# Moving the final add of the softplus step from VectorE to GpSimd in the first pipelined stage

A Trainium2 kernel in raw Bass, reviewed for correctness before it was run.

## The reference

~~~python
import numpy as np
import jax
import jax.numpy as jnp
def _softmax(x, axis=-1):
    return jax.nn.softmax(x, axis=axis)
def _gelu(x):
    return jax.nn.gelu(x, approximate=True)
def _silu(x):
    return jax.nn.silu(x)
def _sigmoid(x):
    return jax.nn.sigmoid(x)
def _layernorm(x, axis=-1, eps=1e-05):
    m = jnp.mean(x, axis=axis, keepdims=True)
    v = jnp.var(x, axis=axis, keepdims=True)
    return (x - m) / jnp.sqrt(v + eps)
def _scatter_add(tgt, idx, src, axis=0):
    return tgt.at[idx].add(src)
def _segment_sum(src, seg, n):
    return jax.ops.segment_sum(src, seg, n)
kernel_name = 'mk_early_fusion_d1_tok_img512_r4_073b1d'
def setup_inputs(seed: int=0):
    np.random.seed(seed)
    _w = jnp.asarray
    def _rec_inputs():
        import jax
        import jax.numpy as jnp
        _rk = jax.random.key(seed)
        x = -0.000178447 + 0.99995 * jax.random.normal(jax.random.fold_in(_rk, 1), (16, 3, 176, 208), jnp.float32)
        txt = -0.051393 + 1.14128 * jax.random.normal(jax.random.fold_in(_rk, 2), (16, 128, 128), jnp.float32)
        return (x, txt)
    x, txt = _rec_inputs()
    def _L0_tok_setup():
        import jax, jax.numpy as jnp
        import numpy as np
        P1, P2, C = (16, 16, 3)
        PW, PH = (176 // P1, 208 // P2)
        key = jax.random.key(seed)
        k1, k2, k3, k4, k5 = jax.random.split(key, 5)
        B, D = (64, 128)
        patch_dim = P1 * P2 * C
        return {'x': jax.random.normal(k1, (B, C, PW * P1, PH * P2), dtype=jnp.float32), 'W': jax.random.normal(k2, (D, patch_dim), dtype=jnp.float32) * 0.02, 'b': jax.random.normal(k3, (D,), dtype=jnp.float32) * 0.02, 'cls_token': jax.random.uniform(k4, (1, 1, D), dtype=jnp.float32), 'pos_emb': jax.random.normal(k5, (1, PW * PH + 1, 1), dtype=jnp.float32)}
    _L0_tok_all = _L0_tok_setup()
    _L0_tok_in = {k: v for k, v in _L0_tok_all.items() if k in ('W', 'b', 'cls_token', 'pos_emb')}
    del _L0_tok_all
    def _L0_attn_setup():
        import jax, jax.numpy as jnp
        import numpy as np
        B, T, DM = (2, 256, 128)
        DS, K = (16, 4)
        DI = DM * 2
        def _pscan(a, b):
            s = jnp.exp(jnp.cumsum(jnp.log(jnp.clip(a, 1e-06)), axis=1))
            return s * jnp.cumsum(b / (s + 1e-08), axis=1)
        def _forward(x, in_w, in_b, conv_w, conv_b, xp_w, xp_b, dt_w, dt_b, A_log, D_skip, out_w, out_b, ln_g, ln_b):
            res = x
            xz = x @ in_w.T + in_b
            x_, z = (xz[..., :DI], xz[..., DI:])
            xc = jax.lax.conv_general_dilated(x_.transpose(0, 2, 1), conv_w, window_strides=(1,), padding=[(K - 1, 0)], feature_group_count=DI, dimension_numbers=('NCH', 'OIH', 'NCH'))
            x_ = (xc + conv_b[None, :, None]).transpose(0, 2, 1)
            x_ = x_ * jax.nn.sigmoid(x_)
            bcd = x_ @ xp_w.T + xp_b
            B_s = bcd[..., :DS]
            C_s = bcd[..., DS:2 * DS]
            dt = jax.nn.softplus(bcd[..., 2 * DS:] @ dt_w.T + dt_b)
            A = -jnp.exp(A_log)
            dA = jnp.exp(dt[..., None] * A)
            dB = dt[..., None] * B_s[:, :, None, :]
            h = _pscan(dA, dB * x_[..., None])
            y = jnp.sum(h * C_s[:, :, None, :], axis=-1) + D_skip * x_
            o = y * (z * jax.nn.sigmoid(z)) @ out_w.T + out_b + res
            mu = jnp.mean(o, axis=-1, keepdims=True)
            var = jnp.mean(jnp.square(o - mu), axis=-1, keepdims=True)
            return (o - mu) / jnp.sqrt(var + 1e-05) * ln_g + ln_b
        key = jax.random.key(seed)
        ks = jax.random.split(key, 16)
        s = 0.02
        inp = {'x': jax.random.normal(ks[0], (B, T, DM), jnp.float32), 'in_w': jax.random.normal(ks[1], (2 * DI, DM), jnp.float32) * s, 'in_b': jnp.zeros((2 * DI,), jnp.float32), 'conv_w': jax.random.normal(ks[2], (DI, 1, K), jnp.float32) * s, 'conv_b': jnp.zeros((DI,), jnp.float32), 'xp_w': jax.random.normal(ks[3], (2 * DS + DI, DI), jnp.float32) * s, 'xp_b': jnp.zeros((2 * DS + DI,), jnp.float32), 'dt_w': jax.random.normal(ks[4], (DI, DI), jnp.float32) * s, 'dt_b': jnp.zeros((DI,), jnp.float32), 'A_log': jnp.log(jnp.broadcast_to(jnp.arange(1, DS + 1, dtype=jnp.float32)[None, :], (DI, DS))), 'D_skip': jnp.ones((DI,), jnp.float32), 'out_w': jax.random.normal(ks[5], (DM, DI), jnp.float32) * s, 'out_b': jnp.zeros((DM,), jnp.float32), 'ln_g': jnp.ones((DM,), jnp.float32), 'ln_b': jnp.zeros((DM,), jnp.float32)}
        return inp
    _L0_attn_all = _L0_attn_setup()
    _L0_attn_in = {k: v for k, v in _L0_attn_all.items() if k in ('in_w', 'in_b', 'conv_w', 'conv_b', 'xp_w', 'xp_b', 'dt_w', 'dt_b', 'A_log', 'D_skip', 'out_w', 'out_b', 'ln_g', 'ln_b')}
    del _L0_attn_all
    def _L0_ffn_setup():
        import jax, jax.numpy as jnp
        import numpy as np
        B, T, D = (4, 2048, 128)
        E, F, CAP = (8, 512, 1024)
        key = jax.random.key(seed)
        ks = jax.random.split(key, 6)
        s = 0.02
        return {'x': jax.random.normal(ks[0], (B, T, D), dtype=jnp.float32), 'Wr': jax.random.normal(ks[1], (D, E), dtype=jnp.float32) * s, 'W1': jax.random.normal(ks[2], (E, D, F), dtype=jnp.float32) * s, 'b1': jax.random.normal(ks[3], (E, F), dtype=jnp.float32) * s, 'W2': jax.random.normal(ks[4], (E, F, D), dtype=jnp.float32) * s, 'b2': jax.random.normal(ks[5], (E, D), dtype=jnp.float32) * s}
    _L0_ffn_all = _L0_ffn_setup()
    _L0_ffn_in = {k: v for k, v in _L0_ffn_all.items() if k in ('Wr', 'W1', 'b1', 'W2', 'b2')}
    del _L0_ffn_all
    return {'x': x, 'txt': txt, 'L0_tok_W': _L0_tok_in['W'], 'L0_tok_b': _L0_tok_in['b'], 'L0_tok_cls_token': _L0_tok_in['cls_token'], 'L0_tok_pos_emb': _L0_tok_in['pos_emb'], 'L0_attn_in_w': _L0_attn_in['in_w'], 'L0_attn_in_b': _L0_attn_in['in_b'], 'L0_attn_conv_w': _L0_attn_in['conv_w'], 'L0_attn_conv_b': _L0_attn_in['conv_b'], 'L0_attn_xp_w': _L0_attn_in['xp_w'], 'L0_attn_xp_b': _L0_attn_in['xp_b'], 'L0_attn_dt_w': _L0_attn_in['dt_w'], 'L0_attn_dt_b': _L0_attn_in['dt_b'], 'L0_attn_A_log': _L0_attn_in['A_log'], 'L0_attn_D_skip': _L0_attn_in['D_skip'], 'L0_attn_out_w': _L0_attn_in['out_w'], 'L0_attn_out_b': _L0_attn_in['out_b'], 'L0_attn_ln_g': _L0_attn_in['ln_g'], 'L0_attn_ln_b': _L0_attn_in['ln_b'], 'L0_ffn_Wr': _L0_ffn_in['Wr'], 'L0_ffn_W1': _L0_ffn_in['W1'], 'L0_ffn_b1': _L0_ffn_in['b1'], 'L0_ffn_W2': _L0_ffn_in['W2'], 'L0_ffn_b2': _L0_ffn_in['b2']}
def reference(x, txt, L0_tok_W, L0_tok_b, L0_tok_cls_token, L0_tok_pos_emb, L0_attn_in_w, L0_attn_in_b, L0_attn_conv_w, L0_attn_conv_b, L0_attn_xp_w, L0_attn_xp_b, L0_attn_dt_w, L0_attn_dt_b, L0_attn_A_log, L0_attn_D_skip, L0_attn_out_w, L0_attn_out_b, L0_attn_ln_g, L0_attn_ln_b, L0_ffn_Wr, L0_ffn_W1, L0_ffn_b1, L0_ffn_W2, L0_ffn_b2):
    import jax
    import jax.numpy as jnp
    def _L0_tok_ref(x, W, b, cls_token, pos_emb):
        import jax, jax.numpy as jnp
        import numpy as np
        P1, P2, C = (16, 16, 3)
        PW, PH = (176 // P1, 208 // P2)
        B = x.shape[0]
        patches = x.reshape(B, C, PW, P1, PH, P2)
        patches = patches.transpose(0, 2, 4, 3, 5, 1).reshape(B, PW * PH, P1 * P2 * C)
        proj = jnp.einsum('bnp,dp->bnd', patches, W) + b
        cls = jnp.broadcast_to(cls_token, (B, 1, cls_token.shape[-1]))
        out = jnp.concatenate([cls, proj], axis=1) + pos_emb
        return out
    def _L0_attn_ref(x, in_w, in_b, conv_w, conv_b, xp_w, xp_b, dt_w, dt_b, A_log, D_skip, out_w, out_b, ln_g, ln_b):
        import jax, jax.numpy as jnp
        import numpy as np
        B, T, DM = (2, 256, 128)
        DS, K = (16, 4)
        DI = DM * 2
        def _pscan(a, b):
            s = jnp.exp(jnp.cumsum(jnp.log(jnp.clip(a, 1e-06)), axis=1))
            return s * jnp.cumsum(b / (s + 1e-08), axis=1)
        def _forward(x, in_w, in_b, conv_w, conv_b, xp_w, xp_b, dt_w, dt_b, A_log, D_skip, out_w, out_b, ln_g, ln_b):
            res = x
            xz = x @ in_w.T + in_b
            x_, z = (xz[..., :DI], xz[..., DI:])
            xc = jax.lax.conv_general_dilated(x_.transpose(0, 2, 1), conv_w, window_strides=(1,), padding=[(K - 1, 0)], feature_group_count=DI, dimension_numbers=('NCH', 'OIH', 'NCH'))
            x_ = (xc + conv_b[None, :, None]).transpose(0, 2, 1)
            x_ = x_ * jax.nn.sigmoid(x_)
            bcd = x_ @ xp_w.T + xp_b
            B_s = bcd[..., :DS]
            C_s = bcd[..., DS:2 * DS]
            dt = jax.nn.softplus(bcd[..., 2 * DS:] @ dt_w.T + dt_b)
            A = -jnp.exp(A_log)
            dA = jnp.exp(dt[..., None] * A)
            dB = dt[..., None] * B_s[:, :, None, :]
            h = _pscan(dA, dB * x_[..., None])
            y = jnp.sum(h * C_s[:, :, None, :], axis=-1) + D_skip * x_
            o = y * (z * jax.nn.sigmoid(z)) @ out_w.T + out_b + res
            mu = jnp.mean(o, axis=-1, keepdims=True)
            var = jnp.mean(jnp.square(o - mu), axis=-1, keepdims=True)
            return (o - mu) / jnp.sqrt(var + 1e-05) * ln_g + ln_b
        return _forward(x, in_w, in_b, conv_w, conv_b, xp_w, xp_b, dt_w, dt_b, A_log, D_skip, out_w, out_b, ln_g, ln_b)
    def _L0_ffn_ref(x, Wr, W1, b1, W2, b2):
        import jax, jax.numpy as jnp
        import numpy as np
        B, T, D = (4, 2048, 128)
        E, F, CAP = (8, 512, 1024)
        Bb, Tt, Dd = x.shape
        N = Bb * Tt
        C = min(CAP, N)
        x_flat = x.reshape(N, Dd)
        logits = x_flat @ Wr
        probs = jax.nn.softmax(logits, axis=0)
        vals, idx = jax.lax.top_k(probs.T, C)
        selected = x_flat[idx]
        h = jax.nn.gelu(jnp.einsum('ecd,edf->ecf', selected, W1) + b1[:, None, :], approximate=False)
        out_e = jnp.einsum('ecf,efd->ecd', h, W2) + b2[:, None, :]
        weighted = vals[..., None] * out_e
        output = jnp.zeros_like(x_flat).at[idx.reshape(-1)].add(weighted.reshape(-1, Dd))
        return output.reshape(Bb, Tt, Dd)
    h = _L0_tok_ref(x, L0_tok_W, L0_tok_b, L0_tok_cls_token, L0_tok_pos_emb)
    h = jnp.concatenate([h, txt], axis=1)
    h = h + _L0_attn_ref(_layernorm(h, axis=-1), L0_attn_in_w, L0_attn_in_b, L0_attn_conv_w, L0_attn_conv_b, L0_attn_xp_w, L0_attn_xp_b, L0_attn_dt_w, L0_attn_dt_b, L0_attn_A_log, L0_attn_D_skip, L0_attn_out_w, L0_attn_out_b, L0_attn_ln_g, L0_attn_ln_b)
    h = h + _L0_ffn_ref(_layernorm(h, axis=-1), L0_ffn_Wr, L0_ffn_W1, L0_ffn_b1, L0_ffn_W2, L0_ffn_b2)
    return h
_drawn_inputs = setup_inputs
def setup_inputs(seed=0):
    import zlib
    import numpy as np
    out = dict(_drawn_inputs(seed))
    spreads = {'L0_attn_in_b': (0.0, 0.8),
     'L0_attn_conv_b': (0.0, 0.8),
     'L0_attn_xp_b': (0.0, 0.8),
     'L0_attn_dt_b': (0.0, 0.8),
     'L0_attn_D_skip': (1.0, 0.6),
     'L0_attn_out_b': (0.0, 0.497),
     'L0_attn_ln_g': (1.0, 0.2),
     'L0_attn_ln_b': (0.0, 0.1)}
    factors = {'L0_tok_b': 2.779,
     'L0_attn_in_w': 8.0,
     'L0_attn_conv_w': 8.0,
     'L0_attn_xp_w': 8.0,
     'L0_attn_dt_w': 8.0,
     'L0_attn_A_log': 8.0,
     'L0_attn_out_w': 8.0,
     'L0_ffn_Wr': 64.0,
     'L0_ffn_W1': 64.0,
     'L0_ffn_b1': 64.0,
     'L0_ffn_W2': 61.273,
     'L0_ffn_b2': 64.0}
    for name, (base, spread) in spreads.items():
        noise = np.random.default_rng([zlib.crc32(name.encode()), seed]).standard_normal(out[name].shape)
        drawn = base * np.exp(spread * noise) if base else spread * noise
        out[name] = jnp.asarray(drawn.astype(out[name].dtype))
    for name, factor in factors.items():
        out[name] = (out[name] * factor).astype(out[name].dtype)
    return out
~~~

## The kernel before

This version passed the check below.

Parts that the change does not touch are left out, as marked.

~~~python
from contextlib import ExitStack
import concourse.bass as bass
from concourse import mybir
ALU = mybir.AluOpType
ACT = mybir.ActivationFunctionType
AX = mybir.AxisListType
F32 = mybir.dt.float32
BF16 = mybir.dt.bfloat16
I32 = mybir.dt.int32
P = 128
B = 16
NPATCH = 143
TI = NPATCH + 1
T = TI + 128
KT = 6
NH = 2
NS = 16
KC = 4
E = 8
FT = 4
CAP = 1024
UNIT = 512
UNITS = E * CAP // UNIT
TPU = UNIT // P
NG = B * T // UNIT
SETS = 6
LOG_FLOOR = -13.815510557964274
LOG_EPS_HALF = 9.210340371976184
SERIES_BELOW = 1.0 / 128
KB = -(-T // P)
NBITS = 30
WAYS = 4
NSTEP = NBITS // 2
S_GONE = -104.0
RANGES = [(0, 16, 16), (16, 48, 8), (64, T - 64, 2)]
V_INB, V_CB, V_DTIN, V_DTB, V_D, V_OUTB, V_LNG, V_LNB, V_EPS, V_LE, V_B1 = 0, 4, 6, 8, 10, 12, 13, 14, 15, 16, 17
NV = V_B1 + E * FT
# ... lines 38 to 43 left out
def skewed(eng, head, tail):
# ... lines 45 to 55 left out
    tail(B - 1, 1, False)
def pipelined(eng, *steps):
    lag = max(g for _, g in steps)
    start = lag + 2 + lag % 2
# ... lines 60 to 69 left out
    for i in range(B, B + lag):
        turn(i)
def freed(eng, sem, b, back, per=1):
    if not isinstance(b, int):
        eng.wait_ge(sem, b * per + (1 - back) * per)
# ... lines 75 to 78 left out
def build_program(nc, patches, txt, tokw, tok_rows, tok_cols, vecs, inw, convw, xpw, xprow, xpb, dtw, alog, outw, wr,
                  w1, w2, b2, ident_c, sel_c, group_c, below_c, mean_c, steps_c, iota_c, place_c, out):
    h_save = nc.dram_tensor("h_save", [P, B, T], F32, kind="Internal").ap()
    x_rows = nc.dram_tensor("x_rows", [B * T, P], F32, kind="Internal").ap()
    with ExitStack() as ctx:
        def sb(name, shape, dt=F32):
            return ctx.enter_context(nc.sbuf_tensor(name, shape, dt))
        def sem(name):
            return ctx.enter_context(nc.semaphore(name))
        bank = [ctx.enter_context(nc.psum_tensor(f"bank{i}", [P, 512], F32)) for i in range(8)]
        WORK = 10952
# ... lines 90 to 92 left out
        xs = sb("xs", [P, B, NH, T])
        dt = sb("dt", [P, B, NH, T])
        dtx = sb("dtx", [P, B, NH, T])
        bc = sb("bc", [96, B, T], BF16)
# ... lines 97 to 126 left out
        hT = view(work, 0, B, T)
        oT = dt[:, :, :, :].rearrange("p b h t -> p (b h t)")[:, 0:B * T].rearrange("p (b t) -> p b t", b=B)
        class Scratch:
            def __init__(self, off=B * T):
# ... lines 131 to 141 left out
        def row(arr, b):
            return arr[:, bass.ds(b, 1), :].rearrange("p o t -> p (o t)")
        def both(arr, b):
            return arr[:, bass.ds(b, 1), :, :].rearrange("p o h t -> p (o h) t")
        stage_done = [sem(f"stage{k}_done") for k in range(3)]
# ... lines 147 to 149 left out
        passed = sem("passed")
        def apart(eng):
            eng.sem_inc(passed, 1)
        block = ctx.enter_context(nc.Block())
        class Norm:
# ... lines 155 to 159 left out
            def pe_mean(self, b, s):
                pe = nc.tensor
                pe.wait_ge(self.src_ok, b + 1)
                freed(pe, self.turn[0].cent, b, self.turn[1])
                pe.matmul(bank[5][:, 0:T], meanm[:, :], row(self.src, b), start=True, stop=True).then_inc(self.mean, 1)
            def pe_var(self, b, s):
                pe = nc.tensor
                pe.wait_ge(self.sq, b + 1)
                freed(pe, self.turn[0].log, b, self.turn[1])
                pe.matmul(bank[6][:, 0:T], meanm[:, :], self.sqb[s], start=True, stop=True).then_inc(self.var, 1)
            def act_square(self, b, s):
                act = nc.scalar
                act.wait_ge(self.cent, b + 1)
                freed(act, self.var, b, 2)
                act.activation(self.sqb[s], row(self.dst, b), ACT.Square).then_inc(self.sq, 1)
            def act_rstd(self, b, s):
# ... lines 176 to 179 left out
                act.wait_ge(self.log, b + 1)
                freed(act, self.out, b, 2)
                act.activation(self.rsb[s], self.logb[s], ACT.Exp, scale=-0.5).then_inc(self.rstd, 1)
            def dve_center(self, b, s):
                dve = nc.vector
                dve.wait_ge(self.mean, b + 1)
                dve.tensor_tensor(row(self.dst, b), row(self.src, b), bank[5][:, 0:T], ALU.subtract).then_inc(
                    self.cent, 1)
            def dve_scale(self, b, s):
                dve = nc.vector
                dve.wait_ge(self.rstd, b + 1)
# ... lines 191 to 193 left out
            sem(n) for n in ("consts_in", "late_in", "tok_mm", "tok_ev", "in_mm", "in_ev", "conv_tap", "conv_ok",
                             "c_exp", "c_log", "c_sig", "x_ok", "pads_ok", "nvec_ok", "negA_exp", "negA_ok",
                             "h_saved"))
        batch_in = [sem(f"batch_in{s}") for s in range(2)]
        m = Scratch()
        pat = [view(first, i * KT * TI, KT, TI) for i in range(2)]
        tokw_s = view(first, 2 * KT * TI, KT, P)
        dlog = [view(first, 2 * KT * TI + KT * P + i * NH * T, NH, T) for i in range(2)]
        tokr_s = m.take(P, rows=3)
        tokc_s = m.take(TI, rows=3)
        xpad = m.two(NH, T + KC - 1)
        norm_in = Norm("norm_in", hT, xn, tok_ev, m)
        EARLY = [(vec[:, :], vecs), (tokw_s, tokw), (tokr_s, tok_rows), (tokc_s, tok_cols), (meanm[:, :], mean_c),
                 (inw_s[:, :], inw), (convw_s[:, :], convw)]
        LATE = [(ident[:, :], ident_c), (xpw_s[:, :, :], xpw), (xprow_s[:, :, :], xprow), (xpb_s[:, :], xpb), (dtw_s[:, :, :], dtw),
                (negA[:, :, :], alog), (outw_s[:, :, :], outw), (wr_s[:, :], wr), (sel[:, :, :], sel_c), (group[:, :], group_c), (below[:, :], below_c),
                (steps[:, :, :], steps_c), (lowx[:, :], iota_c)]
        (w_mm, w_ev, bias_ok, xp_mm, bcf_ev, dt_mm, dt_abs, dt_exp, dt_log, dt_relu, dt_ser, dt_mask, dt_sel, dt_ok,
         dtx_ok, bc_rest, bc_q, bc_mid, bc_low, y_ok) = (sem(n) for n in (
             "w_mm", "w_ev", "bias_ok", "xp_mm", "bcf_ev", "dt_mm", "dt_abs", "dt_exp", "dt_log", "dt_relu",
             "dt_ser", "dt_mask", "dt_sel", "dt_ok", "dtx_ok", "bc_rest", "bc_q", "bc_mid", "bc_low", "y_ok"))
        drel = m.two(NH, T)
        dser, dmask = m.take(NH, T), m.take(NH, T, dtype=I32)
        bcf, bcr = m.two(T, rows=32), m.take(T, rows=32)
        bcq = m.two(T, rows=32, dtype=BF16)
        def steps_pe(pe):
            def setup():
                pe.wait_ge(late_in, 16 * len(LATE))
                for a in range(NH):
                    for k in range(NH):
                        mm = nc.tensor.matmul(bank[(4, 7)[a]][:, 0:NH * P], xprow_s[:, k, a * P:(a + 1) * P],
                                              dtw_s[:, k, :], start=(k == 0), stop=(k == NH - 1))
                    mm.then_inc(w_mm, 1)
                for h in range(NH):
                    for k in range(NH):
                        mm = nc.tensor.matmul(bank[1][:, h:h + 1], dtw_s[:, k, h * P:(h + 1) * P],
                                              vec[:, V_DTIN + k:V_DTIN + k + 1], start=(k == 0), stop=(k == NH - 1))
                mm.then_inc(w_mm, 1)
                pe.wait_ge(w_ev, NH)
                pe.wait_ge(bias_ok, 1)
            def rows(b, s):
                freed(pe, bcf_ev, b, 1)
                apart(pe)
                for k in range(NH):
                    mm = nc.tensor.matmul(bank[1][0:32, 0:T], xpw_s[:, k, :], both(xs, b)[:, k, :],
                                          start=(k == 0), stop=(k == NH - 1))
                mm.then_inc(xp_mm, 1)
            def steps(b, s):
                if isinstance(b, int) and b == 0:
                    setup()
                pe.wait_ge(x_ok, b + 1)
                freed(pe, dt_relu, b, 1, NH)
                for h in range(NH):
                    for k in range(NH):
                        mm = nc.tensor.matmul(bank[(4, 7)[h]][:, 0:T], wdt[:, k, h * P:(h + 1) * P],
                                              both(xs, b)[:, k, :], start=(k == 0), stop=(k == NH - 1))
                mm.then_inc(dt_mm, 1)
            return steps, rows
        def steps_act(act):
            def setup(b, s):
                if not (isinstance(b, int) and b == 0):
                    return
                act.wait_ge(late_in, 16 * len(LATE))
                nc.scalar.activation(negA[:, :, :], negA[:, :, :], ACT.Exp).then_inc(negA_exp, 1)
                for a in range(NH):
                    act.wait_ge(w_mm, a + 1)
                    nc.scalar.copy(wdt[:, a, :], bank[(4, 7)[a]][:, 0:NH * P]).then_inc(w_ev, 1)
                act.wait_ge(bias_ok, 1)
            def sp_a(b, s):
                act.wait_ge(dt_mm, b + 1)
                apart(act)
                for h in range(NH):
                    a = nc.scalar.activation(both(dt, b)[:, h, :], bank[(4, 7)[h]][:, 0:T], ACT.Abs,
                                             bias=dt_bias[:, h:h + 1])
                a.then_inc(dt_abs, 1)
            def sp_e(b, s):
                act.wait_ge(dt_abs, b + 1)
                apart(act)
                nc.scalar.activation(both(dt, b), both(dt, b), ACT.Exp, scale=-1.0).then_inc(dt_exp, 1)
            def sp_l(b, s):
                act.wait_ge(dt_exp, b + 1)
                freed(act, dt_ok, b, 2)
                apart(act)
                nc.scalar.activation(dlog[s], both(dt, b), ACT.Ln, bias=1.0).then_inc(dt_log, 1)
            def rows(b, s):
                act.wait_ge(xp_mm, b + 1)
                freed(act, bc_rest, b, 2)
                nc.scalar.activation(bcf[s], bank[1][0:32, 0:T], ACT.Identity, bias=xpb_s[:, :])
                nc.scalar.activation(row(bc, b)[0:32, :], bank[1][0:32, 0:T], ACT.Identity,
                                     bias=xpb_s[:, :]).then_inc(bcf_ev, 1)
            def middle(b, s):
                act.wait_ge(bc_q, b + 1)
                nc.scalar.copy(row(bc, b)[32:64, :], bcq[s]).then_inc(bc_mid, 1)
            def skip(b, s):
                act.wait_ge(dtx_ok, b + 1)
                for h in range(NH):
                    nc.scalar.activation(both(xs, b)[:, h, :], both(xs, b)[:, h, :], ACT.Copy,
                                         scale=vec[:, V_D + h:V_D + h + 1]).then_inc(y_ok, 1)
            return setup, sp_a, sp_e, sp_l, rows, middle, skip
        def steps_dve(dve):
            def setup(b, s):
                if not (isinstance(b, int) and b == 0):
                    return
                dve.wait_ge(w_mm, NH + 1)
                nc.vector.tensor_tensor(dt_bias[:, :], bank[1][:, 0:NH], vec[:, V_DTB:V_DTB + NH],
                                        ALU.add).then_inc(bias_ok, 1)
                dve.wait_ge(negA_exp, 1)
                nc.vector.tensor_scalar(negA[:, :, :], negA[:, :, :], -1.0, None, ALU.mult).then_inc(negA_ok, 1)
            def relu(b, s):
                dve.wait_ge(dt_abs, b + 1)
                for h in range(NH):
                    nc.vector.tensor_scalar(drel[s][:, h, :], bank[(4, 7)[h]][:, 0:T], dt_bias[:, h:h + 1], 0.0,
                                            ALU.add, ALU.max).then_inc(dt_relu, 1)
            def series(b, s):
                dve.wait_ge(dt_exp, b + 1)
                nc.vector.tensor_scalar(dser, both(dt, b), 1.0 / 3, -0.5, ALU.mult, ALU.add).then_inc(dt_ser, 1)
                nc.vector.tensor_scalar(dmask, both(dt, b), SERIES_BELOW, None, ALU.is_lt).then_inc(dt_mask, 1)
            def series_end(b, s):
                dve.wait_ge(dt_ser, 3 * b + 1)
                nc.vector.tensor_tensor(dser, dser, both(dt, b), ALU.mult).then_inc(dt_ser, 1)
                dve.wait_ge(dt_ser, 3 * b + 2)
                nc.vector.scalar_tensor_tensor(dser, dser, 1.0, both(dt, b), ALU.add, ALU.mult).then_inc(dt_ser, 1)
                dve.wait_ge(dt_ser, 3 * b + 3)
                dve.wait_ge(dt_mask, b + 1)
                dve.wait_ge(dt_log, b + 1)
                apart(dve)
                nc.vector.copy_predicated(dlog[s], dmask, dser).then_inc(dt_sel, 1)
            def total(b, s):
                dve.wait_ge(dt_sel, b + 1)
                dve.wait_ge(dt_relu, 2 * b + 2)
                nc.vector.tensor_tensor(both(dt, b), dlog[s], drel[s], ALU.add).then_inc(dt_ok, 1)
            return setup, relu, series, series_end, total
        def steps_pool(pool):
            def rests(b, s):
                pool.wait_ge(bcf_ev, b + 1)
                apart(pool)
                nc.gpsimd.tensor_tensor(bcr, bcf[s], row(bc, b)[0:32, :], ALU.subtract).then_inc(bc_rest, 1)
                pool.wait_ge(bc_rest, b + 1)
                freed(pool, bc_mid, b, 2)
                apart(pool)
                nc.gpsimd.tensor_copy(bcq[s], bcr).then_inc(bc_q, 1)
                pool.wait_ge(bc_q, b + 1)
                apart(pool)
                nc.gpsimd.tensor_tensor(row(bc, b)[64:96, :], bcr, bcq[s], ALU.subtract).then_inc(bc_low, 1)
                pool.wait_ge(bc_low, b + 1)
            def times_x(b, s):
                pool.wait_ge(dt_ok, b + 1)
                apart(pool)
                nc.gpsimd.tensor_tensor(both(dtx, b), both(dt, b), both(xs, b), ALU.mult).then_inc(dtx_ok, 1)
            return rests, times_x
        def start_sync(sp):
            def load(b, s, first):
                if not first:
                    sp.wait_ge(tok_mm, b - 1)
                sp.dma_start(pat[s], patches[bass.ds(b, 1)].rearrange("o p k n -> (o p) k n")).then_inc(
                    batch_in[s], 16)
                sp.dma_start(row(hT, b)[:, TI:T], txt[:, bass.ds(b, 1), :].rearrange("p o t -> p (o t)")).then_inc(
                    batch_in[s], 16)
            each_batch(sp, load)
        def start_pe(pe):
            pe.wait_ge(consts_in, 16 * len(EARLY))
            def tok(b, s):
                freed(pe, tok_ev, b, 1)
                nc.tensor.matmul(bank[0][:, 0:TI], tokr_s, tokc_s, start=True, stop=False)
                pe.wait_ge(batch_in[s], b * 16 + (32 - 16 * s))
                for k in range(KT):
                    mm = nc.tensor.matmul(bank[0][:, 0:TI], tokw_s[:, k, :], pat[s][:, k, :], start=False,
                                          stop=(k == KT - 1))
                mm.then_inc(tok_mm, 1)
            def inproj(b, s):
                pe.wait_ge(norm_in.out, b + 1)
                freed(pe, in_ev, b, 1)
                for h in range(NH):
                    mm = nc.tensor.matmul(bank[2 + h][:, 0:T],
                                          inw_s[:, h * P:(h + 1) * P], row(xn, b), start=True, stop=True)
                mm.then_inc(in_mm, 1)
            steps, rows = steps_pe(pe)
            pipelined(pe, (norm_in.pe_mean, 1), (tok, 0), (inproj, 2), (norm_in.pe_var, 1), (steps, 5), (rows, 5))
        def start_act(act):
            for dst, src in EARLY:
                act.dma_start(dst, src).then_inc(consts_in, 16)
            nc.scalar.preload_act_table_set("natural_log_exp_and_others")
            act.wait_ge(consts_in, 16 * len(EARLY))
            act.wait_ge(nvec_ok, 1)
            def evict(b, s):
                act.wait_ge(tok_mm, b + 1)
                nc.scalar.copy(row(hT, b)[:, 0:TI], bank[0][:, 0:TI]).then_inc(tok_ev, 1)
            def pad(b, s):
                act.wait_ge(in_mm, b + 1)
                freed(act, conv_ok, b, 2)
                for h in range(NH):
                    a = nc.scalar.activation(xpad[s][:, h, KC - 1:], bank[2 + h][:, 0:T], ACT.Identity, bias=vec[:, V_INB + h:V_INB + h + 1])
                a.then_inc(in_ev, 1)
            def c_e(b, s):
                act.wait_ge(conv_ok, b + 1)
                apart(act)
                nc.scalar.activation(both(dtx, b), both(xs, b), ACT.Exp, scale=-1.0).then_inc(c_exp, 1)
            def c_l(b, s):
                act.wait_ge(c_exp, b + 1)
                apart(act)
                nc.scalar.activation(both(dtx, b), both(dtx, b), ACT.Ln, bias=1.0).then_inc(c_log, 1)
            def c_s(b, s):
                act.wait_ge(c_log, b + 1)
                apart(act)
                nc.scalar.activation(both(dtx, b), both(dtx, b), ACT.Exp, scale=-1.0).then_inc(c_sig, 1)
            setup, sp_a, sp_e, sp_l, rows, middle, skip = steps_act(act)
            pipelined(act, (c_e, 4), (norm_in.act_square, 1), (c_l, 4), (evict, 0), (c_s, 4), (pad, 2),
                      (norm_in.act_rstd, 1), (setup, 5), (sp_a, 5), (rows, 5), (sp_e, 5), (middle, 7), (sp_l, 5),
                      (skip, 8))
        def start_dve(dve):
            for s in range(2):
                nc.vector.memset(xpad[s][:, :, 0:KC - 1], 0.0).then_inc(pads_ok, 1)
            dve.wait_ge(consts_in, 16 * len(EARLY))
            nc.vector.tensor_scalar(nvec[:, :], vec[:, V_INB:V_INB + 2 * NH], -1.0, None, ALU.mult).then_inc(nvec_ok, 1)
            dve.wait_ge(pads_ok, 2)
            def conv(b, s):
                dve.wait_ge(in_ev, b + 1)
                for k in range(KC):
                    for h in range(NH):
                        tap = convw_s[:, h * KC + k:h * KC + k + 1]
                        x_k, to = xpad[s][:, h, k:k + T], both(xs, b)[:, h, :]
                        if k == 0:
                            a = nc.vector.tensor_scalar(to, x_k, tap, vec[:, V_CB + h:V_CB + h + 1], ALU.mult,
                                                        ALU.add)
                        else:
                            dve.wait_ge(conv_tap, b * 7 + (NH * k + h - 1))
                            a = nc.vector.scalar_tensor_tensor(to, x_k, tap, to, ALU.mult, ALU.add)
                        a.then_inc(conv_ok if k == KC - 1 and h == NH - 1 else conv_tap, 1)
            setup, relu, series, series_end, total = steps_dve(dve)
            pipelined(dve, (relu, 6), (norm_in.dve_scale, 2), (norm_in.dve_center, 1), (total, 7), (series, 6),
                      (series_end, 6), (conv, 3), (setup, 5))
        def start_pool(pool):
            for dst, src in LATE:
                pool.dma_start(dst, src).then_inc(late_in, 16)
            def silu(b, s):
                pool.wait_ge(c_sig, b + 1)
                apart(pool)
                nc.gpsimd.tensor_tensor(both(xs, b), both(xs, b), both(dtx, b), ALU.mult).then_inc(x_ok, 1)
            rests, times_x = steps_pool(pool)
            pipelined(pool, (silu, 4), (rests, 6), (times_x, 7))
        TILE = max(NH * g * (1 + tl) for _, tl, g in RANGES)
        m = Scratch(0)
        s_mask, s_u = m.take(TILE), m.take(TILE)
        s_a, s_L, s_w = m.two(TILE), m.two(TILE), m.two(TILE)
        s_c = m.two(512)
        carryL, carryH = m.take(NS, B * NH), m.take(NS, B * NH)
        s_max, s_dead, ones_c = m.take(NS), m.take(NS), m.take(1)
        alive = [m.take(NS, rows=1, dtype=I32) for _ in RANGES]
        alive4 = [m.take(NS // 4, rows=1, dtype=I32) for _ in RANGES]
        S = {n: sem(f"scan_{n}") for n in ("bmm", "cmm", "ccopy", "clip", "logsum", "logtail", "decay", "gate", "src",
                                           "inp", "state", "tail", "out", "added")}
        OF = {"pe": ("bmm", "cmm"), "act": ("ccopy", "decay", "gate"), "pool": ("out", "added"),
              "dve": ("clip", "logsum", "logtail", "src", "inp", "state", "tail")}
        s_zero, s_pads, s_skip, s_flag, s_count = (
            sem(n) for n in ("scan_zero", "scan_pads", "scan_skip", "scan_flag", "scan_count"))
        LAST = len(RANGES) - 1
        def tiles_before(r):
            return sum(B // gb * NS for _, _, gb in RANGES[:r])
        def scan_starts(eng, who):
            for n in OF[who]:
                eng.sem_inc(S[n], 2)
        def until(eng, name, k):
            eng.wait_ge(S[name], k + 3)
        class Tile:
            def __init__(self, r, n, g, s):
                self.t0, self.tl, self.gb = RANGES[r]
                self.carried, self.carries = r > 0, r < LAST
                self.k = tiles_before(r) + n * (B // self.gb) + g
                self.g, self.n, self.s = g, n, s
                self.segs = self.gb * NH
            def flat(self, buf):
                return buf[:, 0:self.segs * (1 + self.tl)]
            def seg(self, buf):
                return self.flat(buf).rearrange("p (s t) -> p s t", s=self.segs)
            def body(self, buf):
                return self.seg(buf)[:, :, 1:]
            def body_bh(self, buf):
                return self.seg(buf).rearrange("p (b h) t -> p b h t", h=NH)[:, :, :, 1:]
            def array(self, arr):
                return arr[:, bass.ds(self.g * self.gb, self.gb), :, self.t0:self.t0 + self.tl]
            def rows_bc(self):
                return bc[:, bass.ds(self.g * self.gb, self.gb), self.t0:self.t0 + self.tl]
            def per_token(self, ap):
                return ap[:, 0:self.gb * self.tl].rearrange("p (b o t) -> p b o t", b=self.gb, o=1).to_broadcast(
                    [P, self.gb, NH, self.tl])
            def carry(self, arr):
                return arr[:, bass.ds(self.n, 1), bass.ds(self.g * self.segs, self.segs)].rearrange("p o s -> p (o s)")
        def tiles(eng, who, before_range, turn):
            def run(r, tile, count):
                turn(tile(0, 0), None)
                if count > 2:
                    with eng.Fori(0, count // 2 - 1) as i:
                        for s in range(2):
                            turn(tile(i * 2 + s + 1, 1 - s), tile(i * 2 + s, s))
                turn(tile(count - 1, 1), tile(count - 2, 0))
                turn(None, tile(count - 1, 1))
            before_range(0)
            run(0, lambda n, s: Tile(0, n, 0, s), NS)
            for r in range(1, len(RANGES)):
                before_range(r)
                eng.wait_ge(s_flag, 2 * r)
                groups = B // RANGES[r][2]
                def skip(states):
                    eng.drain().then_inc(s_skip, 1)
                    for name in OF[who]:
                        eng.sem_inc(S[name], states * groups)
                with eng.Fori(0, NS // 4) as q:
                    with eng.If(eng.value_load(alive4[r][0:1, bass.ds(q, 1)], min_val=0, max_val=P) != 0):
                        with eng.Fori(0, 4) as j:
                            n = eng.snap(q * 4 + j)
                            with eng.If(eng.value_load(alive[r][0:1, bass.ds(n, 1)], min_val=0, max_val=P) != 0):
                                run(r, lambda g, s: Tile(r, n, g, s), groups)
                            with eng.Else():
                                skip(1)
                    with eng.Else():
                        skip(4)
        def scan_pe(pe):
            scan_starts(pe, "pe")
            def count_dead(r):
                if r:
                    pe.wait_ge(s_count, 2 * r - 1)
                    nc.tensor.matmul(bank[4][0:1, 0:NS], ones_c, s_dead, start=True, stop=True).then_inc(s_count, 1)
            def spread(x):
                n = x.gb * x.tl
                until(pe, "src", x.k - 2)
                nc.tensor.matmul(bank[x.s][:, 0:n], sel[:, bass.ds(x.n, 1), :].rearrange("p o m -> p (o m)"),
                                 x.rows_bc(), start=True, stop=True).then_inc(S["bmm"], 1)
                until(pe, "ccopy", x.k - 2)
                nc.tensor.matmul(bank[2 + x.s][:, 0:n],
                                 sel[:, bass.ds(x.n + NS, 1), :].rearrange("p o m -> p (o m)"),
                                 x.rows_bc(), start=True, stop=True).then_inc(S["cmm"], 1)
            tiles(pe, "pe", count_dead, lambda h, t: h and spread(h))
        def scan_act(act):
            scan_starts(act, "act")
            act.wait_ge(h_saved, 16)
            def head(x):
                until(act, "clip", x.k)
                until(act, "state", x.k - 2)
                nc.scalar.activation(x.body(s_a[x.s]), x.body(s_u), ACT.Exp).then_inc(S["decay"], 1)
                until(act, "logtail" if x.carries else "logsum", x.k)
                nc.scalar.activation(x.flat(s_L[x.s]), x.flat(s_L[x.s]), ACT.Tanh, scale=0.5,
                                     bias=vec[:, V_LE:V_LE + 1]).then_inc(S["gate"], 1)
                until(act, "cmm", x.k)
                until(act, "out", x.k - 2)
                nc.scalar.copy(s_c[x.s][:, 0:x.gb * x.tl], bank[2 + x.s][:, 0:x.gb * x.tl]).then_inc(S["ccopy"], 1)
            tiles(act, "act", nothing, lambda h, t: h and head(h))
        def scan_dve(dve):
            scan_starts(dve, "dve")
            dve.wait_ge(h_saved, 16)
            def before_range(r):
# ... lines 544 to 562 left out
            def clip(x):
# ... lines 564 to 568 left out
                for h in range(NH):
                    a = nc.vector.tensor_scalar(x.body_bh(s_u)[:, :, h, :], x.array(dt)[:, :, h, :],
                                                negA[:, h, bass.ds(x.n, 1)], LOG_FLOOR, ALU.mult, ALU.max)
                a.then_inc(S["clip"], 1)
# ... lines 573 to 614 left out
        def scan_pool(pool):
            scan_starts(pool, "pool")
            def sum_up(x):
                until(pool, "tail" if x.carries else "state", x.k)
                until(pool, "ccopy", x.k)
                apart(pool)
                nc.gpsimd.tensor_tensor(x.body_bh(s_w[x.s]), x.body_bh(s_w[x.s]), x.per_token(s_c[x.s]),
                                        ALU.mult).then_inc(S["out"], 1)
                until(pool, "out", x.k)
                until(pool, "added", x.k - 1)
                apart(pool)
                nc.gpsimd.tensor_tensor(x.array(xs), x.array(xs), x.body_bh(s_w[x.s]), ALU.add).then_inc(S["added"], 1)
            tiles(pool, "pool", nothing, lambda h, t: t and sum_up(t))
        (z_mm, z_exp, z_log, z_sig, z_gate, yz_ok, o_mm, o_ok, aff_ok, h2_ok, lg_mm, lg_ev, h_back) = (
# ... lines 629 to 631 left out
        zsig = m.two(NH, T)
        lg = view(dt[:, :, :, :].rearrange("p b h t -> p (b h t)"), B * T, B, T, rows=E)
        norm1, norm2 = Norm("norm_blk", oT, oT, o_ok, m), Norm("norm_moe", hT, xn, h2_ok, m)
        norm1.turn, norm2.turn = (norm2, 2), (norm1, -1)
        def block_pe(pe):
            def z(b, s):
                freed(pe, z_gate, b, 2)
                for h in range(NH):
                    mm = nc.tensor.matmul(bank[2 * s + h][:, 0:T], inw_s[:, (NH + h) * P:(NH + h + 1) * P],
                                          row(xn, b), start=True, stop=True)
                mm.then_inc(z_mm, 1)
            def outproj(b, s):
                pe.wait_ge(yz_ok, b + 1)
                freed(pe, o_ok, b, 1)
                for k in range(NH):
                    mm = nc.tensor.matmul(bank[4][:, 0:T], outw_s[:, k, :], both(dtx, b)[:, k, :],
                                          start=(k == 0), stop=(k == NH - 1))
                mm.then_inc(o_mm, 1)
            def logits(b, s):
                pe.wait_ge(norm2.out, b + 1)
                freed(pe, lg_ev, b, 1)
                nc.tensor.matmul(bank[7][0:E, 0:T], wr_s[:, :], row(xn, b), start=True, stop=True).then_inc(lg_mm, 1)
            pipelined(pe, (norm1.pe_mean, 4), (outproj, 3), (z, 0), (norm2.pe_mean, 5), (norm1.pe_var, 4),
                      (logits, 6), (norm2.pe_var, 5))
        def block_act(act):
            nc.scalar.preload_act_table_set("natural_log_exp_and_others")
            def z_e(b, s):
                act.wait_ge(z_mm, b + 1)
                freed(act, z_gate, b, 2)
                for h in range(NH):
                    a = nc.scalar.activation(zsig[s][:, h, :], bank[2 * s + h][:, 0:T], ACT.Exp, scale=-1.0,
# ... lines 663 to 670 left out
            def logits(b, s):
                act.wait_ge(lg_mm, b + 1)
                nc.scalar.copy(row(lg, b), bank[7][0:E, 0:T]).then_inc(lg_ev, 1)
            pipelined(act, (norm1.act_square, 4), (z_s, 1), (z_e, 0), (norm2.act_square, 5), (norm1.act_rstd, 4),
                      (z_l, 0), (logits, 6), (norm2.act_rstd, 5))
        def block_dve(dve):
            def gate(b, s):
                dve.wait_ge(z_sig, b + 1)
                for h in range(NH):
                    a = nc.vector.scalar_tensor_tensor(both(dtx, b)[:, h, :], bank[2 * s + h][:, 0:T],
                                                       vec[:, V_INB + NH + h:V_INB + NH + h + 1], zsig[s][:, h, :],
                                                       ALU.add, ALU.mult)
# ... lines 683 to 687 left out
            def residual(b, s):
                dve.wait_ge(o_mm, b + 1)
                nc.vector.scalar_tensor_tensor(row(oT, b), bank[4][:, 0:T], vec[:, V_OUTB:V_OUTB + 1],
                                               row(xn, b), ALU.add, ALU.add).then_inc(o_ok, 1)
            pipelined(dve, (norm1.dve_scale, 5), (affine, 5), (norm1.dve_center, 4), (gate, 2), (norm2.dve_scale, 6),
                      (residual, 3), (norm2.dve_center, 5))
        def block_pool(pool):
            def add(b, s):
                pool.wait_ge(aff_ok, b + 1)
                apart(pool)
                nc.gpsimd.tensor_tensor(row(hT, b), row(hT, b), row(oT, b), ALU.add).then_inc(h2_ok, 1)
            def gate_y(b, s):
                pool.wait_ge(z_gate, b + 1)
                apart(pool)
                nc.gpsimd.tensor_tensor(both(dtx, b), both(dtx, b), both(xs, b), ALU.mult).then_inc(yz_ok, 1)
            pool.wait_ge(h_back, 16)
            pipelined(pool, (add, 5), (gate_y, 2))
        bigx = xs[:, :, :, :].rearrange("p b h t -> p (b h t)")
        bigd = dt[:, :, :, :].rearrange("p b h t -> p (b h t)")
        bigy = dtx[:, :, :, :].rearrange("p b h t -> p (b h t)")
        lg_moved, rt_thr, rt_pe, rt_dve, rt_act, place_in, b2_in, w_in = (
# ... lines 709 to 717 left out
        C_MAX, C_NEG, C_SUM, C_INV, C_CNT, C_GT, C_EQ = range(7)
        C_CAND, C_COUNTS, C_THR = 8, 12, 19
# ... lines 720 to 746 left out
        NGA = NG + 1
        EARLY_G = 1
# ... lines 749 to 751 left out
        def group_cp(pool, i, n=UNIT):
            for a in "xh":
                if not (isinstance(i, int) and i == 0):
                    pool.wait_ge(t_mm[a], i)
                    apart(pool)
                nc.gpsimd.tensor_copy(tin[a][:, 0:n], source[a][:, bass.ds(i * UNIT, n)]).then_inc(t_cp[a], 1)
        def group_mm(pe, a, i, n=UNIT):
            pe.wait_ge(t_cp[a], i + 1)
# ... lines 760 to 786 left out
        R_BITS = 8
        R_END = R_BITS + 5 * NSTEP
# ... lines 789 to 827 left out
        RT_SLOTS = 3 + NSTEP + 3
# ... lines 829 to 836 left out
        def route_dve(dve):
# ... lines 838 to 857 left out
            PER = 5
# ... lines 859 to 920 left out
        C = {n: sem(f"slot_{n}") for n in ("hi", "lo", "told", "mm", "cp", "tr", "sum", "idx")}
        M = {n: sem(f"moe_{n}") for n in ("tr", "xe", "hid", "gelu", "out", "bias", "scaled")}
# ... lines 923 to 1125 left out
        def _(dve):
# ... lines 1127 to 1131 left out
            moe_dve(dve)
        @block.gpsimd
        def _(pool):
            for k, stage in enumerate((start_pool, lambda e: (e.wait_ge(h_saved, 16), scan_pool(e)),
# ... lines 1136 to 1140 left out
def kernel(x, txt, L0_tok_W, L0_tok_b, L0_tok_cls_token, L0_tok_pos_emb, L0_attn_in_w, L0_attn_in_b, L0_attn_conv_w,
# ... lines 1142 to 1173 left out
    arrays = {
# ... lines 1175 to 1200 left out
        "iota_c": np.tile(np.arange(P), (P, 1)).astype(ml_dtypes.bfloat16),
        "place_c": place.reshape(P, -1).astype(ml_dtypes.bfloat16),
        "steps_c": np.tile(bits[1::2, None] * np.arange(1, WAYS, dtype=np.int32), (P, 1, 1)),
# ... lines 1204 to 1206 left out
    for name, a in arrays.items():
        ins[name + "_in"] = np.ascontiguousarray(a)
        aps[name] = nc.dram_tensor(name + "_in", a.shape, mybir.dt.from_np(a.dtype), kind="ExternalInput").ap()
    out = nc.dram_tensor("out", (B * T, P), F32, kind="ExternalOutput").ap()
# ... lines 1211 to 1214 left out
~~~

## The change

The step `total`, which adds `dlog` and `drel` to form `dt`, moves off the busy Vector queue onto the Pool queue, ahead of the multiply that consumes it. Pool waits for the selected logarithm through `dt_sel` and for the relu through `dt_relu`, then signals `dt_ok` as before. Vector's `relu` gains a wait on `dt_ok`, so that the two `drel` buffers are not refilled while Pool still reads them. The Vector pipeline becomes one turn shorter.

~~~diff
--- before.py
+++ after.py
@@ -300,8 +300,9 @@
                 dve.wait_ge(negA_exp, 1)
                 nc.vector.tensor_scalar(negA[:, :, :], negA[:, :, :], -1.0, None, ALU.mult).then_inc(negA_ok, 1)
             def relu(b, s):
                 dve.wait_ge(dt_abs, b + 1)
+                freed(dve, dt_ok, b, 2)
                 for h in range(NH):
                     nc.vector.tensor_scalar(drel[s][:, h, :], bank[(4, 7)[h]][:, 0:T], dt_bias[:, h:h + 1], 0.0,
                                             ALU.add, ALU.max).then_inc(dt_relu, 1)
             def series(b, s):
@@ -317,13 +318,9 @@
                 dve.wait_ge(dt_mask, b + 1)
                 dve.wait_ge(dt_log, b + 1)
                 apart(dve)
                 nc.vector.copy_predicated(dlog[s], dmask, dser).then_inc(dt_sel, 1)
-            def total(b, s):
-                dve.wait_ge(dt_sel, b + 1)
-                dve.wait_ge(dt_relu, 2 * b + 2)
-                nc.vector.tensor_tensor(both(dt, b), dlog[s], drel[s], ALU.add).then_inc(dt_ok, 1)
-            return setup, relu, series, series_end, total
+            return setup, relu, series, series_end
         def steps_pool(pool):
             def rests(b, s):
                 pool.wait_ge(bcf_ev, b + 1)
                 apart(pool)
@@ -335,13 +332,18 @@
                 pool.wait_ge(bc_q, b + 1)
                 apart(pool)
                 nc.gpsimd.tensor_tensor(row(bc, b)[64:96, :], bcr, bcq[s], ALU.subtract).then_inc(bc_low, 1)
                 pool.wait_ge(bc_low, b + 1)
+            def total(b, s):
+                pool.wait_ge(dt_sel, b + 1)
+                pool.wait_ge(dt_relu, NH * b + NH)
+                apart(pool)
+                nc.gpsimd.tensor_tensor(both(dt, b), dlog[s], drel[s], ALU.add).then_inc(dt_ok, 1)
             def times_x(b, s):
                 pool.wait_ge(dt_ok, b + 1)
                 apart(pool)
                 nc.gpsimd.tensor_tensor(both(dtx, b), both(dt, b), both(xs, b), ALU.mult).then_inc(dtx_ok, 1)
-            return rests, times_x
+            return rests, total, times_x
         def start_sync(sp):
             def load(b, s, first):
                 if not first:
                     sp.wait_ge(tok_mm, b - 1)
@@ -418,20 +420,20 @@
                         else:
                             dve.wait_ge(conv_tap, b * 7 + (NH * k + h - 1))
                             a = nc.vector.scalar_tensor_tensor(to, x_k, tap, to, ALU.mult, ALU.add)
                         a.then_inc(conv_ok if k == KC - 1 and h == NH - 1 else conv_tap, 1)
-            setup, relu, series, series_end, total = steps_dve(dve)
-            pipelined(dve, (relu, 6), (norm_in.dve_scale, 2), (norm_in.dve_center, 1), (total, 7), (series, 6),
+            setup, relu, series, series_end = steps_dve(dve)
+            pipelined(dve, (relu, 6), (norm_in.dve_scale, 2), (norm_in.dve_center, 1), (series, 6),
                       (series_end, 6), (conv, 3), (setup, 5))
         def start_pool(pool):
             for dst, src in LATE:
                 pool.dma_start(dst, src).then_inc(late_in, 16)
             def silu(b, s):
                 pool.wait_ge(c_sig, b + 1)
                 apart(pool)
                 nc.gpsimd.tensor_tensor(both(xs, b), both(xs, b), both(dtx, b), ALU.mult).then_inc(x_ok, 1)
-            rests, times_x = steps_pool(pool)
-            pipelined(pool, (silu, 4), (rests, 6), (times_x, 7))
+            rests, total, times_x = steps_pool(pool)
+            pipelined(pool, (silu, 4), (total, 7), (rests, 6), (times_x, 7))
         TILE = max(NH * g * (1 + tl) for _, tl, g in RANGES)
         m = Scratch(0)
         s_mask, s_u = m.take(TILE), m.take(TILE)
         s_a, s_L, s_w = m.two(TILE), m.two(TILE), m.two(TILE)
~~~

## The check

The check is the build for the chip, then a run in the instruction-level simulator with its race detector on. The run must end, and the outputs must be finite and agree with the reference within bounds. The ways it can end:

A. it passes
B. a data race: two accesses to the same memory (SBUF, PSUM or DRAM) that nothing orders, a PSUM bank conflict among them
C. a semaphore race: a wait that different increments can meet, or an increment or clear that is not ordered with a wait and can change what the wait sees
D. deadlock or hang: instructions wait on each other for ever, whether the build finds the cycle, the simulator stops, or the run times out
E. NaN or inf turns up in an output or on the way
F. wrong values: finite, but they differ from the reference by more than the check allows
G. a read of memory that was never written or still holds another tile's data, or an access out of bounds
H. the build refuses the kernel: no space, an operand or instruction that the hardware rules do not allow, or a check of the builder such as low-precision accumulation
I. the chip stops the program with an error

## The review, before the run

**`drel` (DVE writes, Pool reads).** Pool waits `dt_relu, NH * b + NH`, and each batch gives two increments, so both halves are written. Reuse is guarded by `freed(dve, dt_ok, b, 2)`, which waits for `total(b-2)`. Safe.

**`dlog` (ACT writes, DVE patches, Pool reads).** `copy_predicated` waits `dt_log`, and Pool waits `dt_sel, b + 1`. `sp_l` waits `dt_ok` two batches back. Safe.

**`both(dt, b)`.** Its earlier readers are `sp_e`, `sp_l`, `series`, the mask and `series_end`. `copy_predicated` is issued only after waits on `dt_ser` 3b+3, `dt_mask` and `dt_log`, so `dt_sel` covers all of them before Pool overwrites. `times_x` waits `dt_ok`. Safe.

**Semaphores.** `dt_ok` has one incrementing engine, one count per batch. `dt_sel` and `dt_relu` stay on DVE. No wait value is ambiguous.

**Deadlock.**
- `relu(b)` in DVE turn b+6 needs `total(b-2)` in Pool turn b+5.
- That needs `dt_sel` from DVE turn b+4 and, through `silu(b+1)`, `c_s` in ACT turn b+5.
- `sp_l(b)` in ACT turn b+5 needs the same `total(b-2)`, but `c_s` precedes `sp_l` in that turn.
- No cycle appears.

**Pipeline bounds.** DVE's lag falls from 7 to 6 and `start` from 10 to 8. It stays even, and the smallest loop batch is 2, so `freed` waits stay positive.

**Build and numerics.** Operands are fp32 SBUF with matching `[P, NH, T]` shapes, as in `times_x`. Pool touches no PSUM, and `apart(pool)` is kept. The arithmetic is the same fp32 add.

**`dser` and `dmask` (single buffers).** These deserve the least trust.
- `series(b)` overwrites both, and `copy_predicated(b-1)` reads both.
- Before, `total(b-1)` stood ahead of `series(b)` in the DVE turn, and its `dve.wait_ge(dt_sel, b + 1)` also proved the previous `copy_predicated` complete. That wait has gone to Pool, and `series` keeps only `dt_exp`.

In most turns another wait stands in. `conv` runs after `series_end` and waits on `conv_tap` from its own, later DVE instructions. With in-order completion, that covers the earlier `copy_predicated`.

`conv` has lag 3, so it last runs in turn 18 (batch 15). The tail is then bare:
- Turn 19 ends with `copy_predicated(13)`.
- Turn 20 runs `relu(14)`, which waits `dt_abs` 15 and `dt_ok` 13. The latter proves only `total(12)`.
- `series(14)` then waits `dt_exp` 15. This comes through `sp_e(14)`, `sp_a(14)` and PE `steps(14)`, whose `dt_relu` wait of 28 proves only `relu(13)`. That instruction stands before `copy_predicated(13)`.
- ACT's `sp_l(13)` and `skip(10)`, issued before `sp_e(14)`, reach only `total(11)` and `dtx_ok` 11.

So nothing shows `copy_predicated(13)` finished when `series(14)` writes `dser` and `dmask`. Batches 14 and 15 in turns 20 and 21 repeat the pattern.

Both accesses are on one engine, so the question is whether the detector accepts queue order for a write after a read. The Trainium skill's VectorE page says the DRAIN between Vector instructions is no data-visibility fence. It measures that for read-after-write only.

The kernel itself suggests the stricter rule. Pool's `rests` ends with `pool.wait_ge(bc_low, b + 1)`, whose visible purpose is to protect the single buffer `bcr` from the next batch's write on the same engine. In the old code the other same-engine reuse here, `drel`, was covered by a later DVE completion through the `dt_ser` waits. No visible same-engine reuse goes without such a wait.

If the detector lets in-order engines overwrite what they have read, everything else checked here passes, and the values would be right.

Chances: A 0.36, B 0.56, C 0.02, D 0.02, E 0.005, F 0.01, G 0.01, H 0.01, I 0.005.

Forecast: B

## The result

The version failed with a data race.

~~~text
RaceCondition: Single-core race (core 0)
WRITE(work) without proper synchronization with prior op READ(work) which is DVE instruction #263, but this WRITE is only synchronized with DVE instructions through #262.
Prior Instruction I-4155 : DVE CopyPredicated out=[dt.float32@first_set+3040:[[3584, 128], [1, 544]]] in=[dt.int32@work_set+8988:[[10952, 128], [1, 544]], dt.float32@work_set+8444:[[10952, 128], [1, 544]]]  update:S[dt_sel]++1
Current Instruction I-4161 : DVE TensorScalarPtr wait:S[dt_exp]>=15 out=[dt.float32@work_set+8444:[[10952, 128], [1, 544]]] in=[dt.float32@dt_set+7616:[[8704, 128], [1, 544]], 0.3333333333333333, -0.5] op0=AluOpType.mult reverse0=False op1=AluOpType.add reverse1=False apply_transpose=False is_tensor_scalar_addr=False is_scalar_tensor_tensor=False is_tensor_tensor_scan=False negate_second_output=False  update:S[dt_ser]++1
~~~

## The repair

A later version passed the same check. Against the failing version:

~~~diff
--- before.py
+++ after.py
@@ -300,18 +300,19 @@
                 dve.wait_ge(negA_exp, 1)
                 nc.vector.tensor_scalar(negA[:, :, :], negA[:, :, :], -1.0, None, ALU.mult).then_inc(negA_ok, 1)
             def relu(b, s):
                 dve.wait_ge(dt_abs, b + 1)
                 freed(dve, dt_ok, b, 2)
                 for h in range(NH):
                     nc.vector.tensor_scalar(drel[s][:, h, :], bank[(4, 7)[h]][:, 0:T], dt_bias[:, h:h + 1], 0.0,
                                             ALU.add, ALU.max).then_inc(dt_relu, 1)
             def series(b, s):
+                freed(dve, dt_sel, b, 1)
                 dve.wait_ge(dt_exp, b + 1)
                 nc.vector.tensor_scalar(dser, both(dt, b), 1.0 / 3, -0.5, ALU.mult, ALU.add).then_inc(dt_ser, 1)
                 nc.vector.tensor_scalar(dmask, both(dt, b), SERIES_BELOW, None, ALU.is_lt).then_inc(dt_mask, 1)
             def series_end(b, s):
                 dve.wait_ge(dt_ser, 3 * b + 1)
                 nc.vector.tensor_tensor(dser, dser, both(dt, b), ALU.mult).then_inc(dt_ser, 1)
                 dve.wait_ge(dt_ser, 3 * b + 2)
                 nc.vector.scalar_tensor_tensor(dser, dser, 1.0, both(dt, b), ALU.add, ALU.mult).then_inc(dt_ser, 1)
                 dve.wait_ge(dt_ser, 3 * b + 3)
~~~

## Why

**The fault.** `dser` and `dmask` are single buffers, not pairs: `dser, dmask = m.take(NH, T), m.take(NH, T, dtype=I32)`. Each batch's `series` overwrites both. The last reader of the previous batch's contents is `nc.vector.copy_predicated(dlog[s], dmask, dser).then_inc(dt_sel, 1)`. So `series(b)` may start only after `copy_predicated(b-1)` has finished.

Before the change, Vector ran `(total, 7), (series, 6)` in that order. In the turn of `series(b)`, `total(b-1)` came first, and its `dve.wait_ge(dt_sel, b + 1)` made Vector see `copy_predicated(b-1)` complete. The change moved `total` to Pool and the wait went with it. `series` was left with only `dve.wait_ge(dt_exp, b + 1)`.

**The message, counted out.** T is 272, so one batch of `[NH, T]` is 544 elements.
- The writing instruction reads `dt_set+7616`, and 7616 / 544 = 14. It waits for `dt_exp` 15. It is the first instruction of `series(14)`, and it writes `work_set+8444`.
- The reader takes `work_set+8444` (`dser`) and `work_set+8988` (`dmask`), which lie 544 apart.
- The reader's output is `first_set+3040`. The `dlog` pair starts at 2·6·144 + 6·128 = 2496 and steps by 544, so this is slot 1, an odd batch. The odd batch just before 14 is 13.

So the pair is `copy_predicated(13)` against `series(14)`.

**Why batch 14 first.** Up to turn 18 `conv` follows `series_end`. Its `conv_tap` waits are on later Vector instructions, which cover the earlier `copy_predicated`. `conv` has lag 3 and ends in turn 18, after `copy_predicated(12)`.

Turn 19 has nothing behind `copy_predicated(13)`. In turn 20, `relu(14)` waits for `dt_ok` 13, which proves only `total(12)`. The `dt_exp` 15 chain runs back through PE `steps(14)` to `relu(13)`, which stands ahead of `copy_predicated(13)`.

The phrase "through #262" fits the last `dt_ser` instruction of batch 13. Vector itself waited for that one, directly before the `copy_predicated`. The printed text does not name #262, so this is an inference.

**The repair.** One line does it: `freed(dve, dt_sel, b, 1)` at the head of `series`. With back = 1, `freed` waits for `dt_sel` to reach b, which is the completion of `copy_predicated(b-1)`. That covers both the `dser` and the `dmask` write.

It is a real ordering edge on the right semaphore, not a change that hides the pair from the detector. It cannot block for ever by itself, because that `copy_predicated` stands earlier in the same queue.

The line is the only difference between the failing version and the passing one. Pool's `total`, the order `(silu, 4), (total, 7), (rests, 6), (times_x, 7)` and the `freed(dve, dt_ok, b, 2)` in `relu` all stay. None of them is wrong in itself; the fault was the wait that left Vector with `total`. The wait in `relu` guards `drel`, a different buffer.

**Not settled.** The run stopped at the first pair, so no run shows whether `series(15)` against `copy_predicated(14)` would also be reported. The code gives it the same lack of cover, and the repair covers it too.

## On a chip

No chip run is shown, and most likely only the checker objects. The Trainium skill's VectorE page measures stale data for a read after a write on this engine, and says one intervening Vector instruction removes it. Here the hazard is a write after a read, which that page does not measure, and the two `relu(14)` instructions stand between.

## The review in hindsight

The review was right, and named the pair exactly: "So nothing shows `copy_predicated(13)` finished when `series(14)` writes `dser` and `dmask`." Two steps decided it.

The first was to ask what else the moved wait had proved: "also proved the previous `copy_predicated` complete. That wait has gone to Pool". The second was not to stop at the steady loop, where `conv` happens to cover the reuse, but to count when `conv` ends and walk the bare turns after it.

It left 0.36 for a pass because it could not settle whether queue order on one engine is accepted for a write after a read. The message's "only synchronized with DVE instructions through #262" answers that: the detector wants a completion wait even between these two Vector instructions.

A small gap is that the walk over Scalar's earlier waits left out `rows(14)`, which runs before `sp_e(14)` and waits for `bc_rest` 13. That reaches Pool's `rests(12)`, behind `total(11)`, so the conclusion stands.

## What to carry to other kernels

When a step moves to another engine, list every wait that leaves the old queue with it, and ask what later instructions there relied on it, single buffers reused by the next batch above all. Between two Vector compute instructions, this detector does not take queue order alone as proof that the earlier one's read has finished. Check the last turns of a software pipeline separately, since a neighbouring step that supplies the ordering by accident may already have ended.
